# Layer-1 kernel construction: even-tap sums and stream-4 scaling moved from GpSimd to the Vector engine

A Trainium2 kernel in raw Bass, reviewed for correctness before it was run.

## The reference

~~~python
import numpy as np
import jax
import jax.numpy as jnp
def _softmax(x, axis=-1):
    return jax.nn.softmax(x, axis=axis)
def _gelu(x):
    return jax.nn.gelu(x, approximate=True)
def _silu(x):
    return jax.nn.silu(x)
def _sigmoid(x):
    return jax.nn.sigmoid(x)
def _layernorm(x, axis=-1, eps=1e-05):
    m = jnp.mean(x, axis=axis, keepdims=True)
    v = jnp.var(x, axis=axis, keepdims=True)
    return (x - m) / jnp.sqrt(v + eps)
def _scatter_add(tgt, idx, src, axis=0):
    return tgt.at[idx].add(src)
def _segment_sum(src, seg, n):
    return jax.ops.segment_sum(src, seg, n)
kernel_name = 'mk_conv_preact_d2_conv_nchw32_r4_a6f6dc'
def setup_inputs(seed: int=0):
    np.random.seed(seed)
    _w = jnp.asarray
    def _rec_inputs():
        import jax
        import jax.numpy as jnp
        _gk = jax.random.key(seed)
        x = -0.0003482 + 1 * jax.random.normal(jax.random.fold_in(_gk, 1), (16, 32, 48, 48), jnp.float32)
        return x
    x = _rec_inputs()
    def _L0_conv_setup():
        import jax, jax.numpy as jnp
        import numpy as np
        K = 9
        PAD = 4
        N_OUT, C_IN = (32, 32)
        def _gaussian_kernels(weight, k):
            sx, sy = (weight[..., 0], weight[..., 1])
            rad = weight[..., 2] / 180.0 * jnp.pi
            c, s = (jnp.cos(rad), jnp.sin(rad))
            sx2, sy2 = (sx * sx, sy * sy)
            a = c * c * sx2 + s * s * sy2
            b = c * s * (sx2 - sy2)
            d = s * s * sx2 + c * c * sy2
            det = a * d - b * b
            ia, ib, id_ = (d / det, -b / det, a / det)
            ax = jnp.arange(k, dtype=jnp.float32) - k // 2
            xx = ax[None, :]
            yy = ax[:, None]
            q = ia[..., None, None] * (xx * xx) + 2.0 * ib[..., None, None] * (xx * yy) + id_[..., None, None] * (yy * yy)
            ker = jnp.exp(-0.5 * q)
            return ker / jnp.sum(ker, axis=(-2, -1), keepdims=True)
        key = jax.random.key(seed)
        k1, k2, k3, k4, k5 = jax.random.split(key, 5)
        x = jax.random.normal(k1, (16, C_IN, 48, 48), jnp.float32)
        sx = jax.random.uniform(k2, (N_OUT, C_IN), jnp.float32, 0.2, 4.0)
        sy = jax.random.uniform(k3, (N_OUT, C_IN), jnp.float32, 0.2, 4.0)
        th = jax.random.uniform(k4, (N_OUT, C_IN), jnp.float32, 0.0, 2.0 * np.pi)
        weight = jnp.stack([sx, sy, th], axis=-1)
        bias = jax.random.normal(k5, (N_OUT,), jnp.float32) * 0.01
        return {'x': x, 'weight': weight, 'bias': bias}
    _L0_conv_all = _L0_conv_setup()
    _L0_conv_in = {k: v for k, v in _L0_conv_all.items() if k in ('weight', 'bias')}
    del _L0_conv_all
    def _L1_conv_setup():
        import jax, jax.numpy as jnp
        import numpy as np
        key = jax.random.key(seed)
        k1, k2 = jax.random.split(key)
        x = jax.random.normal(k1, (8, 32, 63, 63), dtype=jnp.float32)
        weight = jax.random.normal(k2, (32, 32, 5, 5), dtype=jnp.float32)
        return {'x': x, 'weight': weight}
    _L1_conv_all = _L1_conv_setup()
    _L1_conv_in = {k: v for k, v in _L1_conv_all.items() if k in ('weight',)}
    del _L1_conv_all
    return {'x': x, 'L0_conv_weight': _L0_conv_in['weight'], 'L0_conv_bias': _L0_conv_in['bias'], 'L1_conv_weight': _L1_conv_in['weight']}
def reference(x, L0_conv_weight, L0_conv_bias, L1_conv_weight):
    import jax
    import jax.numpy as jnp
    def _L0_conv_ref(x, weight, bias):
        import jax, jax.numpy as jnp
        import numpy as np
        K = 9
        PAD = 4
        N_OUT, C_IN = (32, 32)
        def _gaussian_kernels(weight, k):
            sx, sy = (weight[..., 0], weight[..., 1])
            rad = weight[..., 2] / 180.0 * jnp.pi
            c, s = (jnp.cos(rad), jnp.sin(rad))
            sx2, sy2 = (sx * sx, sy * sy)
            a = c * c * sx2 + s * s * sy2
            b = c * s * (sx2 - sy2)
            d = s * s * sx2 + c * c * sy2
            det = a * d - b * b
            ia, ib, id_ = (d / det, -b / det, a / det)
            ax = jnp.arange(k, dtype=jnp.float32) - k // 2
            xx = ax[None, :]
            yy = ax[:, None]
            q = ia[..., None, None] * (xx * xx) + 2.0 * ib[..., None, None] * (xx * yy) + id_[..., None, None] * (yy * yy)
            ker = jnp.exp(-0.5 * q)
            return ker / jnp.sum(ker, axis=(-2, -1), keepdims=True)
        w = _gaussian_kernels(weight, K)
        out = jax.lax.conv_general_dilated(x, w, window_strides=(1, 1), padding=[(PAD, PAD), (PAD, PAD)], dimension_numbers=('NCHW', 'OIHW', 'NCHW'))
        return out + bias[None, :, None, None]
    def _L1_conv_ref(x, weight):
        import jax, jax.numpy as jnp
        import numpy as np
        k = weight.shape[-1]
        p = k // 2
        xp = jnp.pad(x, ((0, 0), (0, 0), (p, p), (p, p)), mode='reflect')
        H, W = (xp.shape[-2], xp.shape[-1])
        wp = jnp.zeros((weight.shape[0], weight.shape[1], H, W), dtype=x.dtype)
        wp = wp.at[:, :, :k, :k].set(weight)
        shift = -k // 2
        wp = jnp.roll(wp, shift=(shift, shift), axis=(-2, -1))
        x_fft = jnp.fft.fft2(xp)
        w_fft = jnp.fft.fft2(wp)
        out_fft = jnp.einsum('bihw,oihw->bohw', x_fft, w_fft)
        out = jnp.fft.ifft2(out_fft).real
        return out[:, :, p:-p, p:-p]
    def _gn(v, G=16, eps=1e-05):
        B_, C_, H_, W_ = v.shape
        g = v.reshape(B_, G, C_ // G, H_, W_)
        m = jnp.mean(g, axis=(2, 3, 4), keepdims=True)
        s = jnp.var(g, axis=(2, 3, 4), keepdims=True)
        return ((g - m) / jnp.sqrt(s + eps)).reshape(v.shape)
    def _ln_c(v, eps=1e-06):
        m = jnp.mean(v, axis=1, keepdims=True)
        s = jnp.var(v, axis=1, keepdims=True)
        return (v - m) / jnp.sqrt(s + eps)
    def _ln_t(v, eps=1e-05):
        m = jnp.mean(v, axis=-1, keepdims=True)
        s = jnp.var(v, axis=-1, keepdims=True)
        return (v - m) / jnp.sqrt(s + eps)
    def _to_tokens(v):
        B_, C_, H_, W_ = v.shape
        return v.reshape(B_, C_, H_ * W_).transpose(0, 2, 1)
    def _from_tokens(t, like):
        B_, C_, H_, W_ = like.shape
        return t.transpose(0, 2, 1).reshape(B_, C_, H_, W_)
    x = x + _L0_conv_ref(_gn(x), L0_conv_weight, L0_conv_bias)
    x = x + _L1_conv_ref(_gn(x), L1_conv_weight)
    return x
_drawn_inputs = setup_inputs
def setup_inputs(seed=0):
    import zlib
    import numpy as np
    out = dict(_drawn_inputs(seed))
    spreads = {}
    factors = {'L0_conv_bias': 8.0}
    for name, (base, spread) in spreads.items():
        noise = np.random.default_rng([zlib.crc32(name.encode()), seed]).standard_normal(out[name].shape)
        drawn = base * np.exp(spread * noise) if base else spread * noise
        out[name] = jnp.asarray(drawn.astype(out[name].dtype))
    for name, factor in factors.items():
        out[name] = (out[name] * factor).astype(out[name].dtype)
    return out
~~~

## The kernel before

This version passed the check below.

Parts that the change does not touch are left out, as marked.

~~~python
from contextlib import ExitStack
import numpy as np
import concourse.bass as bass
from concourse import mybir
ALU = mybir.AluOpType
ACT = mybir.ActivationFunctionType
AX_X, AX_XY = mybir.AxisListType.X, mybir.AxisListType.XY
F32 = mybir.dt.float32
F16 = mybir.dt.float16
BF16 = mybir.dt.bfloat16
I32 = mybir.dt.int32
P = 128
B, C, H, W = 16, 32, 48, 48
RB = P // C
T = H // RB
IMG = 2
NP = B // IMG
PAIR = T * IMG * W
GROUPS = 16
N_GROUP = (C // GROUPS) * H * W
U = W // 3
OUTN = T * IMG * U
STREAMS = (1, 2, 0, 3, 4)
K1, K2 = 9, 5
PAD1 = 4
G1, G2 = 3, 2
GROUP_ORDER = (1, 0, 2)
KB1, KB2 = 3, 2
U1, U2 = U + G1 - 1, U + G2 - 1
W1 = 3 * (U1 - 1) + 5
W2 = W + 4
R1, R2 = T * IMG, (T + 1) * IMG
X_SCALE = 64.0
W_SCALE = 4096.0
W2_SCALE = W_SCALE / P
OUT_FACTORS = (-1 / 2, 1 / 6, -1 / 6, 1 / 2, 1 / 6, 1 / 3, 2 / 3, 1.0)
EPS = 1e-5
ROUND = 12582912.0
ROOT_BITS = float(0x5F3759DF + 6 * 2**23)
TWO_PI = 6.2831850
NF = len(OUT_FACTORS)
NE = KB1 * RB
SPOS = {j: i + 1 for i, j in enumerate((3, 1, 2, 0, 4))}
PRESUM = (1, 2, 0, 4)
W2SRC = (5, 6, 0, 11, 0)
W2COUNT = (2, 4, 6, 8, 9)
SMALL = 10
WARMING = 13
ZDMA = 6
def table_constants():
    kr = np.arange(P)[:, None] // C
    e = np.arange(NE)[None, :]
    yy = (RB * (e // RB) - e % RB + kr - PAD1).astype(np.float32)
    mask = np.where(np.abs(yy) <= PAD1, 0.0, -1e30).astype(np.float32)
    grp = (np.arange(P) % C) // (C // GROUPS)
    gm = (grp[:, None] == grp[None, :]).astype(np.float32) / np.float32(N_GROUP)
    fac = np.tile(np.array(OUT_FACTORS) / (X_SCALE * W_SCALE), (P, 1))
    return np.concatenate([yy, yy * yy, mask, gm, fac], axis=1).astype(np.float32)
def build(nc, x, w0, bias, w1, tables, out):
    with ExitStack() as ctx:
        def sb(name, shape, dt=F32):
            return ctx.enter_context(nc.sbuf_tensor(name, shape, dt))
        def sem(name):
            return ctx.enter_context(nc.semaphore(name))
        X = sb("X", [P, NP * PAIR])
        P1 = sb("P1", [P, R1, W1])
        Z = sb("Z", [P, R2, W])
# ... lines 68 to 71 left out
        lo = {1: sb("lo1", [P, 5, R1, U1], F16), 2: sb("lo2", [P, 5, R2, U2], F16)}
        wh = {1: sb("wh1", [P, 5, G1 * KB1 * P], F16), 2: sb("wh2", [P, 5, G2 * KB2 * P], F16)}
        wl = {1: sb("wl1", [P, 5, G1 * KB1 * P], F16), 2: sb("wl2", [P, 5, G2 * KB2 * P], F16)}
        m1b = {1: sb("m1b1", [P, OUTN]), 2: sb("m1b2", [P, OUTN])}
        psum_ = {1: sb("ps1", [P, OUTN]), 2: sb("ps2", [P, OUTN])}
# ... lines 77 to 88 left out
        gof = {1: sb("gof1", [P, IMG]), 2: sb("gof2", [P, IMG])}
        tab = sb("tab", [P, 3 * NE + P + NF])
        yy_t, yy2_t, mask_t = (tab[:, i * NE:(i + 1) * NE] for i in range(3))
        group_t = tab[:, 3 * NE:3 * NE + P]
        factor_t = tab[:, 3 * NE + P:]
        osc = {1: factor_t, 2: sb("osc2", [P, NF])}
        prm = sb("prm", [P, C, 3])
        turn = sb("turn", [P, 2, C])
        rnd = sb("rnd", [P, 2, C])
        rnd2 = sb("rnd2", [P, 2, C])
        frac = sb("frac", [P, 2, C])
        sc = sb("sc", [P, 2, C])
        scq = sb("scq", [P, 2, C])
        wq = sb("wq", [P, 2, C])
        q = sb("q", [P, 16, C])
        bt = sb("bt", [P, NE, C])
        ca = pre[2][:, :, 0:NE * C]
        def ca_rows(k):
            return ca[:, k - 1, :].rearrange("p (e o) -> p e o", o=C)
        ak = sb("ak", [P, 4, C])
        arg = sb("arg", [P, K1, NE * C])
        ker = arg
        gt = sb("gt", [P, 5, G1 * NE * C])
        ksg = sb("ksg", [P, G1, C])
        ksum = sb("ksum", [P, C])
        krec = sb("krec", [P, C])
        rs = sb("rs", [P, C])
        NW2 = KB2 * RB
        stage = sb("stage", [P, C, NW2 * K2])
        g2t = sb("g2t", [P, 8, NW2, C])
        wmax = sb("wmax", [P, 1])
        ones = sb("ones", [P, P])
        wclamp = sb("wclamp", [P, 1])
        wpow = sb("wpow", [P, 1], I32)
        winv = sb("winv", [P, 1], I32)
        wsc = sb("wsc", [P, 1])
        banks = ctx.enter_context(nc.psum_tensor("banks", [P, 8, 512], F32))
        BANK = {1: (0, 1, 2, 3, 4), 2: (5, 6, 3, 1, 2)}
        BANK_LAST = (5, 6, 3, 0, 4)
        STAT = {1: banks[:, 7, 0:4], 2: banks[:, 7, 4:8]}
        WMEAN = banks[:, 5, 0:1]
        x_loaded = [sem(f"x_loaded{i}") for i in range(IMG)]
        tab_loaded = sem("tab_loaded")
        prm_loaded = sem("prm_loaded")
        bias_loaded = sem("bias_loaded")
        stage_loaded = sem("stage_loaded")
        z_loaded = sem("z_loaded")
        stored = sem("stored")
        pads_zero = sem("pads_zero")
        stage_zero = sem("stage_zero")
        consts_set = sem("consts_set")
        sums_done = {1: sem("sums1_done"), 2: sem("sums2_done")}
        plain_sums = sem("plain_sums")
        stat_mm = {1: sem("stat1_mm"), 2: sem("stat2_mm")}
        small = {1: sem("small1"), 2: sem("small2")}
        first_step_done = sem("first_step_done")
        std_done = {1: sem("std1_done"), 2: sem("std2_done")}
        norm_done = {1: sem("norm1_done"), 2: sem("norm2_done")}
        pre_done = {1: sem("pre1_done"), 2: sem("pre2_done")}
        s_done = {1: sem("s1_done"), 2: sem("s2_done")}
        hi_done = {1: sem("hi1_done"), 2: sem("hi2_done")}
        lo_done = {1: sem("lo1_done"), 2: sem("lo2_done")}
        conv_mm = {1: sem("conv1_mm"), 2: sem("conv2_mm")}
        m1_read = {1: sem("m1_read1"), 2: sem("m1_read2")}
        mid_done = {1: sem("mid1_done"), 2: sem("mid2_done")}
        res_done = {1: sem("res1_done"), 2: sem("res2_done")}
        out_done = {1: sem("out1_done"), 2: sem("out2_done")}
        last_middle = sem("last_middle")
        dve_w = sem("dve_w")
        pool_w = sem("pool_w")
        exponents_pool = sem("exponents_pool")
        even_done = sem("even_done")
        sin_done = sem("sin_done")
        exp_done = sem("exp_done")
        wh1_done = sem("wh1_done")
        stream4_scaled = sem("stream4_scaled")
        wl1_done = sem("wl1_done")
        wh2_done = sem("wh2_done")
        wl2_done = sem("wl2_done")
        wmean_done = sem("wmean_done")
        ones_set = sem("ones_set")
        def pair(n):
            return X[:, bass.ds(n * PAIR, PAIR)]
        def image(n, i):
            return pair(n).rearrange("p (t m x) -> p t m x", t=T, m=IMG)[:, :, i, :]
        def dram_rows(dram, n, i, k):
            return dram[bass.ds(n * IMG + i, 1)].rearrange("m c (t k) x -> k (m c) t x", k=RB)[k]
        def rows(n, i, k):
            return image(n, i)[k * C:(k + 1) * C]
        def cols(n, v):
            return pair(n).rearrange("p (r u v) -> p (r u) v", u=U, v=3)[:, :, v]
        USED = {1: {0: (1, U1), 1: (1, U1 - 1), 2: (1, U1 - 1), 3: (0, U1), 4: (0, U1 - 1)},
                2: {0: (0, U2), 1: (0, U2), 2: (0, U2), 3: (0, U2), 4: (0, U2 - 1)}}
        NU = {1: U1, 2: U2}
        def dcol(c, k, j):
            lo_, hi_ = USED[c][j]
            return (P1 if c == 1 else P2)[:, :, 3 * lo_ + k:3 * (hi_ - 1) + k + 1:3]
        def tiles(buf, c, i, j):
            lo_, hi_ = USED[c][j]
# ... lines 188 to 199 left out
        def W2PARTS(j):
            return {0: ((0, tap2(0)), (1, tap2(3))),
# ... lines 202 to 204 left out
                    4: ((0, tap2(2)),)}[j]
        def tap(k):
            return ker[:, :, :].rearrange("p (g k) e -> p g k e", k=3)[:, :, k, :]
        def per_row(v):
            return v.unsqueeze(2).to_broadcast([P, NE, C])
        def per_chan(v):
            return v.unsqueeze(1).to_broadcast([P, NE, C])
        centre = arg[:, PAD1, :].rearrange("p (e o) -> p e o", o=C)
        def gtv(i):
            return gt[:, i, :].rearrange("p (g e) -> p g e", g=G1)
        def per_output(v, rows):
            return v[:, :].unsqueeze(1).to_broadcast([P, rows, C])
        PADDED2 = ((1, 1 + W, 1, 0, W, 1), (0, W2, W2 - 1, 1, 3, 1), (W + 1, W + 3, 1, W - 2, W - 4, -1))
# ... lines 218 to 222 left out
        MARK = {}
# ... lines 224 to 234 left out
        def _(sp):
# ... lines 236 to 251 left out
            def shift(n):
                RW = IMG * W
                zf = Z[:, :, :].rearrange("p r x -> p (r x)")
                src = pair(n)
                sp.wait_ge(out_done[1], 5 * n + 5)
                wait(sp, norm_done[2], n)
                sp.dma_start(zf[C:P, 0:PAIR], src[0:P - C, :]).then_inc(z_loaded, 16)
                sp.dma_start(zf[0:C, RW:RW + PAIR], src[P - C:P, :]).then_inc(z_loaded, 16)
                ends = ((0, 0, 1), (1, T, H - 2), (2, T, H - 3), (3, T, 2))
                for k, t, r in ends:
                    kr, tr = r % RB, r // RB
                    sp.dma_start(zf[k * C:(k + 1) * C, t * RW:(t + 1) * RW],
                                 src[kr * C:(kr + 1) * C, tr * RW:(tr + 1) * RW]).then_inc(z_loaded, 16)
            for k in range(2):
                sp.dma_start(prm[k * C:(k + 1) * C], w0.rearrange("o c j -> c o j")).then_inc(prm_loaded, 16)
# ... lines 267 to 295 left out
        def _(dve):
            count = [0]
            def done(ins):
                count[0] += 1
                ins.then_inc(dve_w, 1)
            def stage_end():
                dve.wait_ge(dve_w, count[0])
            tt, ts, stt = nc.vector.tensor_tensor, nc.vector.tensor_scalar, nc.vector.scalar_tensor_tensor
            def angles():
                dve.wait_ge(prm_loaded, 16 * RB)
                done(ts(turn[:, 0, :], prm[:, :, 2], 1.0 / 360.0, None, ALU.mult))
                done(ts(turn[:, 1, :], prm[:, :, 2], 1.0 / 360.0, 0.25, ALU.mult, ALU.add))
                stage_end()
                done(ts(rnd[:, :, :], turn[:, :, :], ROUND, None, ALU.add))
                stage_end()
                done(ts(rnd2[:, :, :], rnd[:, :, :], -ROUND, None, ALU.add))
                stage_end()
                done(tt(frac[:, :, :], turn[:, :, :], rnd2[:, :, :], ALU.subtract))
                MARK["angle"] = count[0]
            def covariance():
                mul = ALU.mult
# ... lines 317 to 320 left out
                done(tt(q[:, 0, :], sc[:, 0, :], sc[:, 1, :], mul))
                stage_end()
                done(tt(q[:, 1, :], scq[:, 1, :], wq[:, 0, :], mul))
                done(tt(q[:, 2, :], scq[:, 0, :], wq[:, 1, :], mul))
                done(tt(q[:, 3, :], scq[:, 0, :], wq[:, 0, :], mul))
                done(tt(q[:, 4, :], scq[:, 1, :], wq[:, 1, :], mul))
                done(tt(q[:, 5, :], wq[:, 0, :], wq[:, 1, :], ALU.subtract))
                stage_end()
                done(tt(q[:, 6, :], q[:, 1, :], q[:, 2, :], ALU.add))
                done(tt(q[:, 7, :], q[:, 3, :], q[:, 4, :], ALU.add))
                done(tt(q[:, 8, :], q[:, 0, :], q[:, 5, :], mul))
                stage_end()
                done(tt(q[:, 9, :], q[:, 6, :], q[:, 7, :], mul))
                done(tt(q[:, 10, :], q[:, 8, :], q[:, 8, :], mul))
                stage_end()
                done(tt(q[:, 11, :], q[:, 9, :], q[:, 10, :], ALU.subtract))
                stage_end()
                done(nc.vector.reciprocal(q[:, 12, :], q[:, 11, :]))
                stage_end()
                done(stt(q[:, 13, :], q[:, 7, :], -0.5, q[:, 12, :], mul, mul))
                done(tt(q[:, 14, :], q[:, 8, :], q[:, 12, :], mul))
                done(stt(q[:, 15, :], q[:, 6, :], -0.5, q[:, 12, :], mul, mul))
                stage_end()
                MARK["quadratic"] = count[0]
            def exponents():
                mul = ALU.mult
                dve.wait_ge(tab_loaded, 16)
                done(tt(centre, per_row(yy2_t), per_chan(q[:, 15, :]), mul))
                for k in range(1, 5):
                    done(ts(ak[:, k - 1, :], q[:, 13, :], float(k * k), None, mul))
                stage_end()
                done(tt(centre, centre, per_row(mask_t), ALU.add))
                stage_end()
                MARK["centre"] = count[0]
                btf = bt[:, :, :].rearrange("p e o -> p (e o)")
                taps = iter(range(1 - PAD1, K1))
                def next_exponent():
                    t = next(taps, None)
                    if t is None:
                        return
                    if t < 0:
                        done(tt(ca_rows(-t), centre, per_chan(ak[:, -t - 1, :]), ALU.add))
                        MARK["offset", -t] = count[0]
                        return
                    if t == PAD1:
                        t = next(taps)
                    k = t - PAD1
                    if abs(k) == PAD1:
                        dve.wait_ge(exponents_pool, 2)
                    else:
                        dve.wait_ge(dve_w, MARK["offset", abs(k)])
                    done(stt(arg[:, t, :], btf, float(k), ca[:, abs(k) - 1, :], mul, ALU.add))
                    if t % 3 == 2:
                        MARK["exponents", t // 3] = count[0]
                first_stats(next_exponent)
                for _ in range(K1):
                    next_exponent()
            def kernel_group(g):
                dve.wait_ge(even_done, g + 1)
                done(tt(gtv(1)[:, g], gtv(0)[:, g], tap(1)[:, g], ALU.add))
                stage_end()
                done(nc.vector.tensor_reduce(ksg[:, g, :], gtv(1)[:, g].rearrange("p (r o) -> p o r", o=C), AX_X, ALU.add))
                stage_end()
                if g > 0:
                    done(tt(ksum[:, :], ksg[:, 0, :] if g == 1 else ksum[:, :], ksg[:, g, :], ALU.add))
            def kernel_scale():
                stage_end()
                done(nc.vector.reciprocal(krec[:, :], ksum[:, :]))
                stage_end()
            def scaled(j, g, src):
                dst = gtv(j)[:, g].rearrange("p (r o) -> p r o", o=C)
                done(stt(dst, src[:, g].rearrange("p (r o) -> p r o", o=C), W_SCALE, per_output(krec, NE), ALU.mult, ALU.mult))
                MARK["scaled", j, g] = count[0]
            def scale_stream1():
                for g in GROUP_ORDER:
                    scaled(1, g, gtv(1))
                done(ts(rs[:, :], krec[:, :], W_SCALE, None, ALU.mult))
            def kernel_stream2():
                for g in GROUP_ORDER:
                    done(tt(gtv(2)[:, g], tap(1)[:, g], gtv(0)[:, g], ALU.subtract))
                for i, g in enumerate(GROUP_ORDER):
                    if i == 0:
                        stage_end()
                    scaled(2, g, gtv(2))
            def kernel_stream0():
                for g in GROUP_ORDER:
                    scaled(0, g, tap(0))
            def kernel_stream3():
                done(stt(gtv(4), tap(1), 2.0, tap(0), ALU.mult, ALU.add))
                stage_end()
                done(stt(gtv(3), tap(2), 4.0, gtv(4), ALU.mult, ALU.add))
                stage_end()
                MARK["free", 4] = count[0]
                for g in GROUP_ORDER:
                    scaled(3, g, gtv(3))
            def low_kernel(k):
                j = STREAMS[k]
                for i, g in enumerate(GROUP_ORDER):
                    dve.wait_ge(wh1_done, G1 * k + i + 1)
                    at = slice(g * NE * C, (g + 1) * NE * C)
                    tt(wl[1][:, j, at], gt[:, j, at], wh[1][:, j, at], ALU.subtract).then_inc(wl1_done, 1)
            def layer2_largest():
                dve.wait_ge(stage_loaded, 16 * RB)
                done(nc.vector.tensor_reduce(wmax[:, :], stage[:, :, :].rearrange("p o e -> p (o e)"), AX_X, ALU.max,
                                             apply_absolute_value=True))
                MARK["largest2"] = count[0]
            def layer2_scale():
                dve.wait_ge(wmean_done, 1)
                done(ts(wclamp[:, :], WMEAN, 1e-30, None, ALU.max))
                stage_end()
                done(ts(wpow[:, :], wclamp[:, :].bitcast(I32), 0x7F800000, None, ALU.bitwise_and))
                stage_end()
                done(ts(winv[:, :], wpow[:, :], -1.0, float(0x7F000000), ALU.mult, ALU.add))
                done(ts(osc[2][:, :], factor_t, wpow[:, :].bitcast(F32), W_SCALE / W2_SCALE, ALU.mult, ALU.mult))
                stage_end()
                done(ts(wsc[:, :], winv[:, :].bitcast(F32), W2_SCALE, None, ALU.mult))
                stage_end()
                MARK["scale2"] = count[0]
            def low_layer2():
                m = 0
                for k in range(5):
                    j = STREAMS[k]
                    dve.wait_ge(pool_w, W2SRC[k])
                    for g, src in W2PARTS(j):
                        m += 1
                        dve.wait_ge(wh2_done, m)
                        sl = slice(g * NW2 * C, (g + 1) * NW2 * C)
                        stt(wl[2][:, j, sl].rearrange("p (e o) -> p e o", o=C), src, wsc[:, 0:1],
                            wh[2][:, j, sl].rearrange("p (e o) -> p e o", o=C), ALU.mult, ALU.subtract).then_inc(wl2_done, 1)
            def first_stats(fill):
                mean, ex2 = mom[1][:, 0, :], mom[1][:, 1, :]
                steps = [0]
                def landed(ins):
                    steps[0] += 1
                    ins.then_inc(first_step_done, 1)
                    fill()
                    dve.wait_ge(first_step_done, steps[0])
# ... lines 458 to 460 left out
                landed(tt(var[1][:, :], ex2, msq[1][:, :], ALU.add))
                landed(ts(vare[1][:, :], var[1][:, :], 0.0, EPS, ALU.max, ALU.add))
                landed(ts(rcp[1][:, :].bitcast(I32), vare[1][:, :].bitcast(I32), -0.5, ROOT_BITS, ALU.mult, ALU.add))
                for _ in range(3):
                    landed(stt(msq[1][:, :], vare[1][:, :], -0.5 / (X_SCALE * X_SCALE), rcp[1][:, :], ALU.mult, ALU.mult))
# ... lines 466 to 469 left out
            def small_stats(c, n):
# ... lines 471 to 479 left out
                dve.wait_ge(small[c], at + 3)
                ts(vare[c][:, :], var[c][:, :], 0.0, EPS, ALU.max, ALU.add).then_inc(small[c], 1)
                dve.wait_ge(std_done[c], n + 1 if c == 2 else n)
                nc.vector.reciprocal(rcp[c][:, :], std[c][:, :]).then_inc(small[c], 1)
# ... lines 484 to 487 left out
                dve.wait_ge(small[c], at + 7)
                ts(msq[c][:, :], var[c][:, :], -0.5, 1.5, ALU.mult, ALU.add).then_inc(small[c], 1)
                dve.wait_ge(small[c], at + 8)
                tt(gsc[c][:, :], msq[c][:, :], rcp[c][:, :], ALU.mult).then_inc(small[c], 1)
# ... lines 492 to 498 left out
            def last_normalise():
# ... lines 500 to 502 left out
                dve.wait_ge(pre_done[2], 4 * n)
                src = Z[:, :, :].rearrange("p (t m) x -> p t m x", m=IMG)[:, :, i, :]
                dst = P2[:, :, :].rearrange("p (t m) x -> p t m x", m=IMG)[:, :, i, :]
                for d0, d1, ds_, s0, s1, ss in PADDED2:
                    ins = ts(dst[:, :, d0:d1:ds_], src[:, :, s0:s1:ss], gsc[2][:, i:i + 1], gof[2][:, i:i + 1],
                             ALU.mult, ALU.add)
                ins.then_inc(norm_done[2], 1)
            def stream3(c, n):
                dve.wait_ge(norm_done[c], IMG * (n + 1))
# ... lines 512 to 582 left out
            exponents()
            for g in range(G1):
                kernel_group(g)
            stream3(1, 0)
# ... lines 587 to 712 left out
        def _(act):
# ... lines 714 to 716 left out
            def channel_sums(c, n, shared=False):
# ... lines 718 to 721 left out
                kinds = ((1, ACT.Square),) if shared else ((0, ACT.Identity), (1, ACT.Square))
                count = 0
                for i in range(IMG):
                    if c == 1:
                        act.wait_ge(x_loaded[i], 16 * RB * (n + 1))
                    for kind, function in kinds:
                        wait(act, sums_done[c], 2 * IMG * n + count)
                        addressed(act)
                        col = IMG * kind + i
                        nc.scalar.activation(waste, image(n, i), function,
                                             accum_out=sums[c][:, col:col + 1]).then_inc(sums_done[c], 1)
                        count += 1
            def standard_deviation(c, n):
                act.wait_ge(small[c], SMALL * n + 4)
# ... lines 736 to 747 left out
            def normalise2(n, shared=False):
                act.wait_ge(small[2], SMALL * (n + 1))
                act.wait_ge(z_loaded, ZDMA * 16 * (n + 1))
                wait(act, s_done[2], 5 * n)
                wait(act, pre_done[2], 4 * n)
                for i in range(IMG - 1 if shared else IMG):
                    src = Z[:, :, :].rearrange("p (t m) x -> p t m x", m=IMG)[:, :, i, :]
                    dst = P2[:, :, :].rearrange("p (t m) x -> p t m x", m=IMG)[:, :, i, :]
                    for d0, d1, ds_, s0, s1, ss in PADDED2:
                        ins = nc.scalar.activation(dst[:, :, d0:d1:ds_], src[:, :, s0:s1:ss], ACT.Identity,
                                                   bias=gof[2][:, i:i + 1], scale=gsc[2][:, i:i + 1])
                    ins.then_inc(norm_done[2], 1)
            def high_half(c, n, k):
                j = STREAMS[k]
                act.wait_ge(s_done[c], 5 * n + SPOS[j])
                wait(act, conv_mm[c], 5 * n + k + 1 - 5)
                nc.scalar.copy(half(hi, c, j), full(c, j)).then_inc(hi_done[c], 1)
            def read_m1(c, n):
                act.wait_ge(conv_mm[c], 5 * n + 1)
                wait(act, mid_done[c], 2 * n)
                nc.scalar.activation(m1b[c][:, :], banks[:, BANK[c][0], 0:OUTN], ACT.Identity,
                                     bias=bias_c[c][:, 0:1], scale=osc[c][:, 0:1]).then_inc(m1_read[c], 1)
            def high_kernel(k):
                j = STREAMS[k]
                if j == 4:
                    act.wait_ge(stream4_scaled, 1)
                for g in GROUP_ORDER:
                    if j != 4:
                        act.wait_ge(dve_w, MARK["scaled", j, g])
                    at = slice(g * NE * C, (g + 1) * NE * C)
                    nc.scalar.copy(wh[1][:, j, at], gt[:, j, at]).then_inc(wh1_done, 1)
            def high_layer2():
                for k in range(5):
                    j = STREAMS[k]
                    act.wait_ge(pool_w, W2SRC[k])
                    act.wait_ge(dve_w, MARK["scale2"])
                    for g, src in W2PARTS(j):
                        ins = nc.scalar.mul(wh[2][:, j, g * NW2 * C:(g + 1) * NW2 * C].rearrange("p (e o) -> p e o", o=C),
                                            src, wsc[:, 0:1])
                        ins.then_inc(wh2_done, 1)
            act.wait_ge(dve_w, MARK["angle"])
            nc.scalar.activation(sc[:, :, :], frac[:, :, :], ACT.Sin, scale=TWO_PI).then_inc(sin_done, 1)
            channel_sums(1, 0)
            act.wait_ge(consts_set, 1)
            nc.scalar.activation(warm[:, :], bias_c[2][:, :], ACT.Exp)
            for g in range(G1):
                act.wait_ge(dve_w, MARK["exponents", g])
                nc.scalar.activation(ker[:, 3 * g:3 * g + 3, :], arg[:, 3 * g:3 * g + 3, :], ACT.Exp).then_inc(exp_done, 1)
                if g == 2:
                    normalise1(0)
            high_half(1, 0, 0)
            high_kernel(0)
# ... lines 800 to 867 left out
            with act.Fori(2, NP - 2) as n:
                step(n)
            step(NP - 2, ahead=False)
            last_steps()
        @block.gpsimd
        def _(pool):
            nc.gpsimd.memset(stage[:, :, :], 0.0).then_inc(stage_zero, 1)
            nc.gpsimd.memset(P1[:, :, :], 0.0).then_inc(pads_zero, 1)
            nc.gpsimd.memset(bias_c[2][:, :], 0.0).then_inc(consts_set, 1)
            nc.gpsimd.memset(ones[:, :], 1.0 / P).then_inc(ones_set, 1)
            tt, ts = nc.gpsimd.tensor_tensor, nc.gpsimd.tensor_scalar
            count = [0]
            def done(ins):
                count[0] += 1
                ins.then_inc(pool_w, 1)
            def stage_end():
                pool.wait_ge(pool_w, count[0])
            def exponent_terms():
                pool.wait_ge(tab_loaded, 16)
                pool.wait_ge(dve_w, MARK["quadratic"])
                tt(bt[:, :, :], per_row(yy_t), per_chan(q[:, 14, :]), ALU.mult).then_inc(exponents_pool, 1)
                pool.wait_ge(dve_w, MARK["centre"])
                tt(ca_rows(4), centre, per_chan(ak[:, 3, :]), ALU.add).then_inc(exponents_pool, 1)
            def even_taps(g):
                pool.wait_ge(exp_done, g + 1)
                tt(gtv(0)[:, g], tap(0)[:, g], tap(2)[:, g], ALU.add).then_inc(even_done, 1)
            def layer2_taps1():
                pool.wait_ge(stage_loaded, 16 * RB)
                done(tt(g2t[:, 0, :, :], tap2(0), tap2(2), ALU.add))
                done(tt(g2t[:, 2, :, :], tap2(3), tap2(4), ALU.add))
                done(tt(g2t[:, 4, :, :], tap2(4), tap2(3), ALU.subtract))
            def layer2_taps2():
                done(ts(g2t[:, 7, :, :], tap2(1), 2.0, None, ALU.mult))
            def layer2_taps3():
                stage_end()
                done(tt(g2t[:, 1, :, :], g2t[:, 0, :, :], tap2(1), ALU.add))
                done(tt(g2t[:, 3, :, :], tap2(1), g2t[:, 0, :, :], ALU.subtract))
            def layer2_taps4():
                done(tt(g2t[:, 5, :, :], g2t[:, 7, :, :], tap2(0), ALU.add))
                done(ts(g2t[:, 0, :, :], tap2(2), 4.0, None, ALU.mult))
                stage_end()
                done(tt(g2t[:, 7, :, :], g2t[:, 5, :, :], g2t[:, 0, :, :], ALU.add))
                stage_end()
                done(ts(g2t[:, 5, :, :], tap2(4), 2.0, None, ALU.mult))
                stage_end()
                done(tt(g2t[:, 6, :, :], g2t[:, 5, :, :], tap2(3), ALU.add))
                assert count[0] == W2SRC[3], count[0]
            def pre_sums(c, n):
                for i in range(4):
                    pre_sum(nc.gpsimd, pool, c, n, i)
            def scale_stream4():
                pool.wait_ge(dve_w, MARK["free", 4])
                for g in range(G1):
                    src = tap(2)[:, g, :].rearrange("p (e o) -> p e o", o=C)
                    ins = tt(gtv(4)[:, g, :].rearrange("p (e o) -> p e o", o=C), src, per_output(rs, NE), ALU.mult)
                ins.then_inc(stream4_scaled, 1)
            def residual(c, n):
                last = c == 2 and isinstance(n, int) and n == NP - 1
                columns = ((0, psum_), (1, pdif)) if last else ((0, psum_), (1, pdif), (2, psum_))
                for i, (v, src) in enumerate(columns):
                    if i == 0:
                        pool.wait_ge(mid_done[c], 2 * n + 1)
                        if c == 1:
                            pool.wait_ge(norm_done[1], IMG * (n + 1))
                        else:
                            pool.wait_ge(z_loaded, ZDMA * 16 * (n + 1))
                            pool.wait_ge(sums_done[2], 2 * IMG * (n + 1) - (IMG if last else 0))
                            if last:
                                pool.wait_ge(plain_sums, IMG)
                    if i == 1:
                        pool.wait_ge(mid_done[c], 2 * n + 2)
                    addressed(pool)
                    tt(cols(n, v), cols(n, v), src[c][:, :], ALU.add).then_inc(res_done[c], 1)
            exponent_terms()
            layer2_taps1()
            even_taps(0)
            even_taps(1)
            even_taps(2)
            pool.wait_ge(pads_zero, 1)
            pre_sums(1, 0)
            layer2_taps2()
            layer2_taps3()
            scale_stream4()
            def step(n, prep, first=False, last=False):
                early = isinstance(n, int) and n < 2
                if early:
                    residual(1, n)
                if first:
                    layer2_taps4()
                if prep and not first and not early:
                    pre_sums(1, n + 1)
                if not first and not last:
                    pre_sums(2, n - 1)
                if not last and not early:
                    residual(1, n)
                if prep and not first and early:
                    pre_sums(1, n + 1)
                if last:
                    pool.wait_ge(pre_done[2], 4 * (n - 1) + 1)
                    for i in range(1, 4):
                        pre_sum(nc.gpsimd, pool, 2, n - 1, i)
                if not first:
                    residual(2, n - 1)
            step(0, True, first=True)
            step(1, True)
            with pool.Fori(2, NP - 1) as n:
                step(n, True)
            step(NP - 1, False)
            step(NP, False, last=True)
        @block.tensor
        def _(pe):
            KB = {1: KB1, 2: KB2}
            G = {1: G1, 2: G2}
# ... lines 981 to 985 left out
            def spans(c, j, g, b):
# ... lines 987 to 990 left out
                u0 = 1 if g == 0 and j != 4 else 0
                u1 = U - 1 if g == G1 - 1 and j != 0 else U
                return rows_out, rows_in, (u0, u1)
            def conv_stream(c, n, k, first=False, final=False):
# ... lines 995 to 997 left out
                if c == 1:
                    steps.sort(key=lambda gb: (GROUP_ORDER.index(gb[0]), gb != (1, 1)))
                dst = banks[:, (BANK_LAST if final else BANK[c])[k], 0:OUTN].rearrange("p (r u) -> p r u", u=U)
                parts = ((wh, hi), (wh, lo), (wl, hi))
                for part, (wbuf, xbuf) in enumerate(parts):
# ... lines 1003 to 1006 left out
                    if part == 2 and first:
                        pe.wait_ge(wl1_done, G1 * (k + 1))
                    for i, (g, b) in enumerate(steps):
                        if first and part == 0 and i % KB1 == 0:
                            pe.wait_ge(wh1_done, G1 * k + i // KB1 + 1)
                        block_at = b if c == 1 else KB2 - 1 - b
                        at = (g * KB[c] + block_at) * P
                        (o0, o1), (i0, i1), (u0, u1) = spans(c, j, g, b)
                        ins = nc.tensor.matmul(dst[:, o0:o1, u0:u1], wbuf[c][:, j, at:at + P],
                                               xbuf[c][:, j, i0:i1, g + u0:g + u1],
                                               start=(part == 0 and i == 0),
                                               stop=(part == 2 and i == len(steps) - 1))
                ins.then_inc(conv_mm[c], 1)
            def bank_free(c, n, k, final=False):
                if c == 1:
# ... lines 1022 to 1041 left out
            def step(n, prep, ahead, first=False, last=False):
                early = isinstance(n, int) and n < 2
                if not last:
                    for k in range(5):
                        bank_free(1, n, k)
                        conv_stream(1, n, k, first)
                        if k == 2 and first:
                            pe.wait_ge(ones_set, 1)
                            pe.wait_ge(dve_w, MARK["largest2"])
                            nc.tensor.matmul(WMEAN, ones[:, :], wmax[:, :], start=True, stop=True).then_inc(wmean_done, 1)
                            stats(1, 1)
# ... lines 1053 to 1067 left out
            stats(1, 0)
            pe.wait_ge(exp_done, G1)
            for _ in range(WARMING):
                nc.tensor.matmul(banks[:, BANK[2][1], 0:P], group_t, group_t, start=True, stop=True)
# ... lines 1072 to 1078 left out
def kernel(x, L0_conv_weight, L0_conv_bias, L1_conv_weight):
# ... lines 1080 to 1089 left out
    args = [nc.dram_tensor(f"in_{k}", a.shape, mybir.dt.from_np(a.dtype), kind="ExternalInput").ap()
            for k, a in arrays.items()]
    out = nc.dram_tensor("out", (B, C, H, W), F32, kind="ExternalOutput").ap()
# ... lines 1093 to 1096 left out
~~~

## The change

The Winograd-style weight preparation of the first convolution used GpSimd for two steps: the sum of the even taps, and the scaled copy of tap 2 that forms stream 4. The new version does both on the Vector engine, inside `kernel_group` and at the end of `kernel_stream3`. Stream 4 therefore uses the same `scaled` helper and `dve_w` marks as the other four streams. Two semaphores and the `rs` tensor disappear, and GpSimd is free to start the pre-sums and the layer-2 taps earlier.

~~~diff
--- before.py
+++ after.py
@@ -111,9 +111,8 @@
         gt = sb("gt", [P, 5, G1 * NE * C])
         ksg = sb("ksg", [P, G1, C])
         ksum = sb("ksum", [P, C])
         krec = sb("krec", [P, C])
-        rs = sb("rs", [P, C])
         NW2 = KB2 * RB
         stage = sb("stage", [P, C, NW2 * K2])
         g2t = sb("g2t", [P, 8, NW2, C])
         wmax = sb("wmax", [P, 1])
@@ -156,13 +155,11 @@
         last_middle = sem("last_middle")
         dve_w = sem("dve_w")
         pool_w = sem("pool_w")
         exponents_pool = sem("exponents_pool")
-        even_done = sem("even_done")
         sin_done = sem("sin_done")
         exp_done = sem("exp_done")
         wh1_done = sem("wh1_done")
-        stream4_scaled = sem("stream4_scaled")
         wl1_done = sem("wl1_done")
         wh2_done = sem("wh2_done")
         wl2_done = sem("wl2_done")
         wmean_done = sem("wmean_done")
@@ -375,9 +372,11 @@
                 first_stats(next_exponent)
                 for _ in range(K1):
                     next_exponent()
             def kernel_group(g):
-                dve.wait_ge(even_done, g + 1)
+                dve.wait_ge(exp_done, g + 1)
+                done(tt(gtv(0)[:, g], tap(0)[:, g], tap(2)[:, g], ALU.add))
+                stage_end()
                 done(tt(gtv(1)[:, g], gtv(0)[:, g], tap(1)[:, g], ALU.add))
                 stage_end()
                 done(nc.vector.tensor_reduce(ksg[:, g, :], gtv(1)[:, g].rearrange("p (r o) -> p o r", o=C), AX_X, ALU.add))
                 stage_end()
@@ -393,9 +392,8 @@
                 MARK["scaled", j, g] = count[0]
             def scale_stream1():
                 for g in GROUP_ORDER:
                     scaled(1, g, gtv(1))
-                done(ts(rs[:, :], krec[:, :], W_SCALE, None, ALU.mult))
             def kernel_stream2():
                 for g in GROUP_ORDER:
                     done(tt(gtv(2)[:, g], tap(1)[:, g], gtv(0)[:, g], ALU.subtract))
                 for i, g in enumerate(GROUP_ORDER):
@@ -409,11 +407,12 @@
                 done(stt(gtv(4), tap(1), 2.0, tap(0), ALU.mult, ALU.add))
                 stage_end()
                 done(stt(gtv(3), tap(2), 4.0, gtv(4), ALU.mult, ALU.add))
                 stage_end()
-                MARK["free", 4] = count[0]
                 for g in GROUP_ORDER:
                     scaled(3, g, gtv(3))
+                for g in GROUP_ORDER:
+                    scaled(4, g, tap(2))
             def low_kernel(k):
                 j = STREAMS[k]
                 for i, g in enumerate(GROUP_ORDER):
                     dve.wait_ge(wh1_done, G1 * k + i + 1)
@@ -768,13 +767,10 @@
                 nc.scalar.activation(m1b[c][:, :], banks[:, BANK[c][0], 0:OUTN], ACT.Identity,
                                      bias=bias_c[c][:, 0:1], scale=osc[c][:, 0:1]).then_inc(m1_read[c], 1)
             def high_kernel(k):
                 j = STREAMS[k]
-                if j == 4:
-                    act.wait_ge(stream4_scaled, 1)
                 for g in GROUP_ORDER:
-                    if j != 4:
-                        act.wait_ge(dve_w, MARK["scaled", j, g])
+                    act.wait_ge(dve_w, MARK["scaled", j, g])
                     at = slice(g * NE * C, (g + 1) * NE * C)
                     nc.scalar.copy(wh[1][:, j, at], gt[:, j, at]).then_inc(wh1_done, 1)
             def high_layer2():
                 for k in range(5):
@@ -887,11 +883,8 @@
                 pool.wait_ge(dve_w, MARK["quadratic"])
                 tt(bt[:, :, :], per_row(yy_t), per_chan(q[:, 14, :]), ALU.mult).then_inc(exponents_pool, 1)
                 pool.wait_ge(dve_w, MARK["centre"])
                 tt(ca_rows(4), centre, per_chan(ak[:, 3, :]), ALU.add).then_inc(exponents_pool, 1)
-            def even_taps(g):
-                pool.wait_ge(exp_done, g + 1)
-                tt(gtv(0)[:, g], tap(0)[:, g], tap(2)[:, g], ALU.add).then_inc(even_done, 1)
             def layer2_taps1():
                 pool.wait_ge(stage_loaded, 16 * RB)
                 done(tt(g2t[:, 0, :, :], tap2(0), tap2(2), ALU.add))
                 done(tt(g2t[:, 2, :, :], tap2(3), tap2(4), ALU.add))
@@ -914,14 +907,8 @@
                 assert count[0] == W2SRC[3], count[0]
             def pre_sums(c, n):
                 for i in range(4):
                     pre_sum(nc.gpsimd, pool, c, n, i)
-            def scale_stream4():
-                pool.wait_ge(dve_w, MARK["free", 4])
-                for g in range(G1):
-                    src = tap(2)[:, g, :].rearrange("p (e o) -> p e o", o=C)
-                    ins = tt(gtv(4)[:, g, :].rearrange("p (e o) -> p e o", o=C), src, per_output(rs, NE), ALU.mult)
-                ins.then_inc(stream4_scaled, 1)
             def residual(c, n):
                 last = c == 2 and isinstance(n, int) and n == NP - 1
                 columns = ((0, psum_), (1, pdif)) if last else ((0, psum_), (1, pdif), (2, psum_))
                 for i, (v, src) in enumerate(columns):
@@ -939,16 +926,12 @@
                     addressed(pool)
                     tt(cols(n, v), cols(n, v), src[c][:, :], ALU.add).then_inc(res_done[c], 1)
             exponent_terms()
             layer2_taps1()
-            even_taps(0)
-            even_taps(1)
-            even_taps(2)
             pool.wait_ge(pads_zero, 1)
             pre_sums(1, 0)
             layer2_taps2()
             layer2_taps3()
-            scale_stream4()
             def step(n, prep, first=False, last=False):
                 early = isinstance(n, int) and n < 2
                 if early:
                     residual(1, n)
~~~

## The check

The check is the build for the chip, then a run in the instruction-level simulator with its race detector on. The run must end, and the outputs must be finite and agree with the reference within bounds. The ways it can end:

A. it passes
B. a data race: two accesses to the same memory (SBUF, PSUM or DRAM) that nothing orders, a PSUM bank conflict among them
C. a semaphore race: a wait that different increments can meet, or an increment or clear that is not ordered with a wait and can change what the wait sees
D. deadlock or hang: instructions wait on each other for ever, whether the build finds the cycle, the simulator stops, or the run times out
E. NaN or inf turns up in an output or on the way
F. wrong values: finite, but they differ from the reference by more than the check allows
G. a read of memory that was never written or still holds another tile's data, or an access out of bounds
H. the build refuses the kernel: no space, an operand or instruction that the hardware rules do not allow, or a check of the builder such as low-precision accumulation
I. the chip stops the program with an error

## The review, before the run

**Even taps.** `kernel_group` now waits `exp_done` for `g + 1`, the count that GpSimd used to wait for. ScalarE raises it once per group after writing `ker[:, 3g:3g+3]`, so taps 0, 1 and 2 of the group are all ready. The sum into `gtv(0)[:, g]` is followed by `stage_end()` before `gtv(1)` reads it. `kernel_stream2` reads `gtv(0)` later still. Safe.

**Reuse of `gt[0]`.** `kernel_stream0` overwrites it after `kernel_stream2` has read it. The `stage_end()` at `i == 0` in `kernel_stream2` already separates the two. Safe.

**`gt[4]` as scratch, then result.** The scratch write is followed by `stage_end()`, then by the read into `gtv(3)`, then by a second `stage_end()`. Only then does `scaled(4, g, tap(2))` write. The write-after-write and write-after-read pairs are both closed. `krec` is closed by the `stage_end()` that ends `kernel_scale`.

**Stream 4 to ScalarE and back.** `high_kernel(4)` waits `MARK["scaled", 4, g]`. `scaled` sets that mark for every g in `GROUP_ORDER`, and the Vector block is traced before the ScalarE block. `low_kernel(4)` waits `wh1_done` of 13, 14 and 15. In the old version it also needed `kernel_stream3` earlier on the Vector engine, through `MARK["free", 4]`, so no new cycle appears.

**Counts.** Each new Vector instruction goes through `done`, so `count[0]`, `stage_end` and all later marks shift together. `exp_done` reaches 3, and both the Vector engine and TensorE wait for at most 3. The visible users of `rs`, `even_done`, `stream4_scaled` and `MARK["free", 4]` are all removed.

**Shapes and numerics.** `scaled(4, g, tap(2))` has the same form as the existing `scaled(0, g, tap(0))`. The product changes from tap·(krec·4096) to (tap·4096)·krec. Multiplying by a power of two only shifts the exponent, so the result is unchanged.

**Orderings that GpSimd lost.**
- `pre[2]` is the storage of `ca`. GpSimd first rewrites it in `pre_sums(2, 0)`, after `residual(1, 0)` waited `mid_done[1]`. The Vector engine raises that after its own waits on the exponent work. Safe.
- The pads of `P1` keep `pool.wait_ge(pads_zero, 1)`.
- `residual(1, 0)` keeps its waits on `mid_done` and `norm_done`.
- The `g2t` readers on ScalarE and the Vector engine still wait `pool_w` through `W2SRC`.

**Least trusted: `g2t[:, 0]` on GpSimd.** `layer2_taps3` issues `pool_w` operations 5 and 6, which read slot 0. `layer2_taps4` overwrites slot 0 with operation 8, `ts(g2t[:, 0, :, :], tap2(2), 4.0, ...)`. The last `stage_end()` before it waits for only 4.

In the old version `scale_stream4` sat after operation 6. Its increment probably reached `mid_done[1]` through ScalarE or the Vector engine, and `residual(1, 0)` waits for that. That return path is gone. `high_layer2` cannot replace it, because it needs `pool_w` of 11 and so must follow `read_m1(1, 0)`.

What remains is program order on one engine, for a write after reads. Both operations are elementwise, so each GpSimd core reads and later rewrites its own 16 partitions in order. Three residual additions and operation 7 stand between them. The Trainium skill's GPSIMD page warns only of reads of partitions that another core wrote, which is not this case.

The values are therefore right. The doubt is whether the race detector accepts same-engine order for a write after a read. The author did place a `stage_end()` before the similar reuse of slot 5, which keeps the doubt alive.

**Other failures.** Nothing is newly read before it is written, and SBUF use falls. No PSUM access moves.

Chances: A 0.57, B 0.35, C 0.01, D 0.02, E 0.01, F 0.01, G 0.01, H 0.02, I 0.00.

Forecast: A.

## The result

The version failed with a data race.

~~~text
RaceCondition: Single-core race (core 0)
WRITE(g2t) without proper synchronization with prior op READ(g2t) which is Pool instruction #21, but this WRITE is only synchronized with Pool instructions through #19.
Prior Instruction I-2075 :  PL TensorTensor out=[dt.float32@g2t_set+768:[[2048, 128], [1, 256]]] in=[dt.float32@stage_set+3:[[1280, 128], [5, 8], [40, 32]], dt.float32@g2t_set:[[2048, 128], [1, 256]]] op=AluOpType.subtract  update:S[pool_w]++1
Current Instruction I-2089 :  PL TensorScalarPtr out=[dt.float32@g2t_set:[[2048, 128], [1, 256]]] in=[dt.float32@stage_set+2:[[1280, 128], [5, 8], [40, 32]], 4] op0=AluOpType.mult reverse0=False op1=AluOpType.bypass reverse1=False apply_transpose=False is_tensor_scalar_addr=False is_scalar_tensor_tensor=False is_tensor_tensor_scan=False negate_second_output=False  update:S[pool_w]++1
~~~

## The repair

A later version passed the same check. Against the failing version:

~~~diff
--- before.py
+++ after.py
@@ -890,18 +890,19 @@
                 done(tt(g2t[:, 2, :, :], tap2(3), tap2(4), ALU.add))
                 done(tt(g2t[:, 4, :, :], tap2(4), tap2(3), ALU.subtract))
             def layer2_taps2():
                 done(ts(g2t[:, 7, :, :], tap2(1), 2.0, None, ALU.mult))
             def layer2_taps3():
                 stage_end()
                 done(tt(g2t[:, 1, :, :], g2t[:, 0, :, :], tap2(1), ALU.add))
                 done(tt(g2t[:, 3, :, :], tap2(1), g2t[:, 0, :, :], ALU.subtract))
             def layer2_taps4():
+                stage_end()
                 done(tt(g2t[:, 5, :, :], g2t[:, 7, :, :], tap2(0), ALU.add))
                 done(ts(g2t[:, 0, :, :], tap2(2), 4.0, None, ALU.mult))
                 stage_end()
                 done(tt(g2t[:, 7, :, :], g2t[:, 5, :, :], g2t[:, 0, :, :], ALU.add))
                 stage_end()
                 done(ts(g2t[:, 5, :, :], tap2(4), 2.0, None, ALU.mult))
                 stage_end()
                 done(tt(g2t[:, 6, :, :], g2t[:, 5, :, :], tap2(3), ALU.add))
                 assert count[0] == W2SRC[3], count[0]
~~~

## Why

**The fault.** Two GpSimd instructions read `g2t` slot 0 and a later one rewrites it, and after the change no semaphore wait between them shows that the reads have completed.

The reads are in `layer2_taps3`: `done(tt(g2t[:, 1, :, :], g2t[:, 0, :, :], tap2(1), ALU.add))` and `done(tt(g2t[:, 3, :, :], tap2(1), g2t[:, 0, :, :], ALU.subtract))`. Counting `done` calls in issue order gives three in `layer2_taps1`, one in `layer2_taps2`, then these two. They are `pool_w` operations 5 and 6.

`step(0, True, first=True)` then runs `residual(1, 0)` and `layer2_taps4`. There operation 7 writes slot 5, and operation 8, `done(ts(g2t[:, 0, :, :], tap2(2), 4.0, None, ALU.mult))`, writes slot 0.

The message matches. A slot holds 8 × 32 = 256 elements, so `g2t_set+768` is slot 3, and the prior instruction is the subtract of operation 6. The current instruction writes `g2t_set` from offset 0 with a multiply by 4, which is operation 8.

**Why it is unordered.** The last `stage_end()` before operation 8 opens `layer2_taps3`, when the count is 4. Operations 5 and 6 are issued back to back. If operation 6 is #21, operation 5 is #20, and synchronisation "only ... through #19" covers neither.

**What the change removed.** Neither the layer-2 lines nor their order among themselves changed. In the passing version `scale_stream4()` stood between `layer2_taps3()` and `step(0, ...)`. Its last instruction raised `stream4_scaled`, and `high_kernel` waited for it on ScalarE.

From there the order probably went, through `wh1_done` or ScalarE's later work and then TensorE or the Vector engine, to `mid_done[1]`. `residual(1, 0)` waits for that semaphore, so GpSimd learned in a roundabout way that its operations through 6 had finished. With the call gone, nothing visible that GpSimd raises with or after operation 6 returns to it before operation 8. The write-after-read had never had a guard of its own.

**The repair.** The one added line is `stage_end()` at the head of `layer2_taps4`. It makes GpSimd wait for `pool_w` 6, so both reads have completed before slot 0 is rewritten. It is a real completion wait, not a hint to the checker. It cannot block for ever, because operations 5 and 6 come earlier in the same queue and wait for nothing later.

Everything else in the change stays in the repaired version, which passed. That covers the even-tap sums on the Vector engine, `scaled(4, g, tap(2))`, the `dve_w` marks, and the removal of `rs`, `even_done` and `stream4_scaled`. None of it needed correcting.

**Not settled.** The lines that raise `mid_done` are left out, so the exact old return path is inferred. That the later `stage_end()` calls alone would not do follows from their positions after operation 8. Moving the new wait to just before operation 8 should serve equally well (not run).

## On a chip

Harm on a chip is unlikely, though no chip run shows it. By the Trainium skill's "GPSIMD Engine Reference", each core handles its own 16 partitions and starts the next instruction after finishing its share of the last. Both accesses are elementwise over all 128 partitions, with at least operation 7 and the residual additions between them, so each core should read slot 0 before rewriting it.

## The review in hindsight

The review named the exact cause, the `g2t[:, 0]` rewrite after `scale_stream4` left, and forecast A with B at 0.35. Its count of operations 5, 6 and 8 against a last wait of 4 agrees with the message.

Its argument that the values come out right was not the error, and it asked the right question: "whether the race detector accepts same-engine order for a write after a read". The wrong step was to give acceptance the better odds with nothing in the code to support it. The check runs a race detector, so correct values do not settle it.

The code held evidence on that doubt. In `layer2_taps4`, a `stage_end()` stands between operation 9 and operation 10, `done(ts(g2t[:, 5, :, :], tap2(4), 2.0, None, ALU.mult))`. Operation 10 reads only `tap2(4)`, and operation 7's earlier write of slot 5 is already covered by the preceding `stage_end()` at count 8. The only hazard left for that wait is operation 9's read of slot 5, a same-engine write-after-read on GpSimd.

The review saw this wait but used it only to say that it "keeps the doubt alive". Working out that it serves no other hazard would have favoured B.

## What to carry to other kernels

When a cross-engine handshake is deleted, list every later reuse on the signalling engine, because the handshake may have ordered accesses it was not written for. Count the last completion wait before each overwrite against the count of the last read of that buffer. The detector here did not accept GpSimd program order for a write after a read, so to pass such a check the reuse needs an order made by semaphores, direct or through another engine, or by an explicit drain, even where the values would come out right.
